# A change to a kernel

A Trainium2 kernel in raw Bass. Each change is traced through the code before it is run; then its result is given, and at the end why.

## The inputs

The reference program's inputs, by name, type and shape:

~~~text
x: float32 [4, 1024, 256]
ctx_1024: float32 [4, 77, 256]
mask_BxS2_bk0: bool [4, 77]
L0_attn_Wq: float32 [128, 256]
L0_attn_bq: float32 [128]
L0_attn_Wk: float32 [128, 256]
L0_attn_bk: float32 [128]
L0_attn_Wv: float32 [128, 256]
L0_attn_bv: float32 [128]
L0_attn_Wo: float32 [256, 128]
L0_attn_bo: float32 [256]
L0_xattn_w_q: float32 [256, 256]
L0_xattn_b_q: float32 [256]
L0_xattn_w_kv: float32 [256, 512]
L0_xattn_b_kv: float32 [512]
L0_xattn_w_out: float32 [256, 256]
L0_xattn_b_out: float32 [256]
L0_ffn_ln_g: float32 [256]
L0_ffn_ln_b: float32 [256]
L0_ffn_w1: float32 [1024, 256]
L0_ffn_w2: float32 [256, 1024]
L1_attn_Wq: float32 [256, 256]
L1_attn_bq: float32 [256]
L1_attn_Wk: float32 [256, 256]
L1_attn_bk: float32 [256]
L1_attn_Wv: float32 [256, 256]
L1_attn_bv: float32 [256]
L1_attn_Wo: float32 [256, 256]
L1_attn_bo: float32 [256]
L1_attn_conv_w: float32 [16, 16, 3]
L1_attn_conv_b: float32 [16]
L1_xattn_ln_x_g: float32 [256]
L1_xattn_ln_x_b: float32 [256]
L1_xattn_ln_l_g: float32 [256]
L1_xattn_ln_l_b: float32 [256]
L1_xattn_q_gamma: float32 [64]
L1_xattn_k_gamma: float32 [64]
L1_xattn_W_q: float32 [256, 256]
L1_xattn_W_kv: float32 [256, 512]
L1_xattn_W_out: float32 [256, 256]
L1_xattn_b_out: float32 [256]
L1_ffn_gate_w: float32 [8, 256]
L1_ffn_w_gate: float32 [8, 256, 352]
L1_ffn_w_up: float32 [8, 256, 352]
L1_ffn_w_down: float32 [8, 352, 256]
L1_ffn_sw_gate: float32 [256, 704]
L1_ffn_sw_up: float32 [256, 704]
L1_ffn_sw_down: float32 [704, 256]
~~~

## The kernel

This version passes the check below. Parts that the changes do not touch are left out, as marked.

~~~python
import math
from contextlib import ExitStack
import concourse.bass as bass
from concourse import mybir
F32 = mybir.dt.float32
F32R = mybir.dt.float32r
BF16 = mybir.dt.bfloat16
F16 = mybir.dt.float16
I32 = mybir.dt.int32
U32 = mybir.dt.uint32
ALU = mybir.AluOpType
ACT = mybir.ActivationFunctionType
# ... lines 13 to 203 left out
def stage_causal_attention(core, w):
# ... lines 205 to 227 left out
    with ExitStack() as ctx:
# ... lines 229 to 251 left out
        with nc.Block() as block:
# ... lines 253 to 266 left out
            def _(t):
                with t.Fori(0, B) as b:
# ... lines 269 to 320 left out
                    def project(j):
                        t.wait_ge(mixT_ready.sem, mixT_ready.at(TB * b + j + 1))
                        t.wait_ge(added.sem, added.at(TB * b + j))
                        t.matmul(out_at(j), mixT[j % 2][:], wo[:], start=True, stop=True).then_inc(projected.sem, 1)
                    for j in range(TB + 3):
# ... lines 326 to 331 left out
                        if 0 <= j - 3 < TB:
                            project(j - 3)
# ... lines 334 to 420 left out
def stage_context_attention(core, w):
# ... lines 422 to 425 left out
    U = DC * TB
# ... lines 427 to 461 left out
    with ExitStack() as ctx:
# ... lines 463 to 498 left out
        with nc.Block() as block:
# ... lines 500 to 547 left out
            def _(t):
# ... lines 549 to 595 left out
                def project(tile):
                    t.wait_ge(mixT_ready.sem, mixT_ready.at(tile + 1))
                    t.wait_ge(added.sem, added.at(tile))
                    for ch in range(DC):
                        last = t.matmul(out_bank, mixT[:, ch, :], wo[:, ch, :], start=ch == 0, stop=ch == DC - 1)
                    last.then_inc(projected.sem, 1)
# ... lines 602 to 627 left out
                for u in range(ALL + TAIL):
# ... lines 629 to 636 left out
                    if u >= 8 and u % 2 == 0:
                        filled_before(u)
                        project((u - 8) // 2)
# ... lines 640 to 743 left out
                def add(tile):
                    v.wait_ge(biased.sem, biased.at(4 * (tile // TB) + 4))
                    v.wait_ge(projected.sem, projected.at(tile + 1))
                    v.tensor_tensor(X[:, tile, :], out_bank, X[:, tile, :], ALU.add).then_inc(added.sem, 1)
# ... lines 748 to 1366 left out
                    def add(g):
                        for tile in range(4):
                            bank = (4 + tile) * BANK
                            v.wait_ge(summed.sem, summed.at(4 * g + tile + 1))
                            v.scalar_tensor_tensor(X[:, 4 * g + tile, :], PS[:, bank:bank + D], out2,
                                                   X[:, 4 * g + tile, :], ALU.mult, ALU.add)\
                                .then_inc(residual.sem, 1)
# ... lines 1374 to 1382 left out
def stage_conv_attention(core, w):
# ... lines 1384 to 1390 left out
    U = TB * H
    ALL = U * B
    PAIRS = U // 2
# ... lines 1394 to 1434 left out
    with ExitStack() as ctx:
# ... lines 1436 to 1481 left out
        with nc.Block() as block:
# ... lines 1483 to 1554 left out
            def _(t):
# ... lines 1556 to 1603 left out
                def project(b, k, groups):
                    t.wait_ge(normalized.sem, normalized.at(groups))
                    t.wait_ge(mixT_ready.sem, mixT_ready.at(4 * b + 4))
                    if k:
                        t.wait_ge(added.sem, added.at(4 * b + k))
                    for i in range(2):
                        for ch in range(DC):
                            last = t.matmul(back_bank[:, i * D:(i + 1) * D], turned_mix(b, 2 * k + i)[:, ch, :],
                                            wo[:, ch, :], start=ch == 0, stop=ch == DC - 1)
                    last.then_inc(projected.sem, 1)
# ... lines 1614 to 1647 left out
                for u in range(ALL + TAIL):
# ... lines 1649 to 1671 left out
                    if b and at in OUT_FILL:
                        project(b - 1, OUT_FILL[at], groups)
# ... lines 1674 to 1686 left out
            def _(a):
# ... lines 1688 to 1741 left out
                def values(b, side, part):
                    if part == 0:
                        a.wait_ge(v_ready.sem, v_ready.at(4 * b + 4))
                        if b:
                            a.wait_ge(mixed.sem, mixed.at(PAIRS * b - (0 if side else PAIRS // 2)))
# ... lines 1747 to 1857 left out
                def add(b, k):
                    rows = X[:, TB * b + 2 * k:TB * b + 2 * k + 2, :]
                    v.wait_ge(biased.sem, biased.at(4 * b + 4))
                    v.wait_ge(projected.sem, projected.at(4 * b + k + 1))
                    v.tensor_tensor(rows, back_bank.rearrange("p (i d) -> p i d", i=2), rows, ALU.add)\
                        .then_inc(added.sem, 1)
# ... lines 1864 to 1943 left out
    for i, k in enumerate(turned):
        k.passed(32 * len(range(i, PAIRS * B, 3)))
    mixed.passed(PAIRS * B)
# ... lines 1947 to 1952 left out
def stage_latent_attention(core, w):
# ... lines 1954 to 1956 left out
    U = H * TB
    PAIRS = U // 2
# ... lines 1959 to 1996 left out
    with ExitStack() as ctx:
# ... lines 1998 to 2189 left out
        with nc.Block() as block:
# ... lines 2191 to 2201 left out
            def _(t):
# ... lines 2203 to 2207 left out
                        last = t.transpose(bank(k)[:, q * P:(q + 1) * P], n.xn[:, 4 * half + q, ch * P:(ch + 1) * P],
                                           core.ident[:])
                    last.then_inc(n.turned.sem, 1)
                def multiply_qk(b, j):
                    t.wait_ge(n.xT_ready.sem, n.xT_ready.at(4 * b + 4))
                    if j >= 2:
                        t.wait_ge(raw_ready.sem, raw_ready.at(TB * b + j - 1))
                    for ch in range(DC):
                        last = t.matmul(bank(j % 2), n.xT[:, ch, j * P:(j + 1) * P], wqk[:, ch, :], start=ch == 0,
                                        stop=ch == DC - 1)
                    last.then_inc(qk_summed.sem, 1)
                def multiply_v(b, j):
                    if j < 2:
                        t.wait_ge(raw_ready.sem, raw_ready.at(TB * b + TB))
                    else:
                        t.wait_ge(v_left.sem, v_left.at(TB * b + j - 1))
                    for ch in range(DC):
                        last = t.matmul(bank(j % 2)[:, 0:D], n.xT[:, ch, j * P:(j + 1) * P], wv[:, ch, :],
                                        start=ch == 0, stop=ch == DC - 1)
                    last.then_inc(v_summed.sem, 1)
                def turn_qk(b, j):
                    t.wait_ge(unit_ready.sem, unit_ready.at(TB * b + j + 1))
                    t.wait_ge(probs_ready.sem, probs_ready.at(U * b))
                    if j >= 2:
                        t.wait_ge(qk_ready.sem, qk_ready.at(2 * (TB * b + j) - 2))
                    for part in range(2):
                        for h in range(H):
                            twice = unit[j % 2][:, part * H + h, :, :].rearrange("p a e -> p (a e)")
                            last = t.transpose(turned_qk(j, part)[:, h, :], twice, core.ident[:])
                    last.then_inc(qk_turned.sem, 1)
                def scores(b, u):
                    j, h = split(u)
                    g = U * b + u
                    if u == 0:
                        t.wait_ge(qk_ready.sem, qk_ready.at(2 * TB * (b + 1)))
                        t.wait_ge(v_left.sem, v_left.at(TB * (b + 1)))
                        t.wait_ge(cleared.sem, cleared.at(3))
                    if u >= 2:
                        t.wait_ge(probs_ready.sem, probs_ready.at(g - 1))
                    query = QS[:, h, j * P:(j + 1) * P]
                    for half in range(2):
                        cols = slice(half * HALF, (half + 1) * HALF)
                        t.matmul(scores_at(u)[:, cols], query, KH[:, h, cols], start=True, stop=False)
                        t.matmul(scores_at(u)[:, cols], query, KL[:, h, cols], start=False, stop=True)
                    t.matmul(scores_at(u)[:, S:W], query, ctx_KH[:, b, h, :], start=True, stop=False)
                    t.matmul(scores_at(u)[:, S:W], query, ctx_KL[:, b, h, :], start=False, stop=True)\
                        .then_inc(scored.sem, 1)
                def mix_values(b, p):
                    h, pair = p % H, PAIRS * b + p
                    if p == 0:
                        t.wait_ge(v_low.sem, v_low.at(TB * (b + 1)))
                    t.wait_ge(turned[2 * pair % 4].sem, unit_turned(2 * pair))
                    t.wait_ge(turned[(2 * pair + 1) % 4].sem, unit_turned(2 * pair + 1))
                    if p % 2 == 0:
                        t.wait_ge(mixT_ready.sem, mixT_ready.at(pair))
                    mix_bank = mix_at(pair)
                    def moving(part, k):
                        return probsT[pair % 3][:, part * KB + k, :, :].rearrange("p i q -> p (i q)")
                    for k in range(TB):
                        for part in range(2):
                            t.matmul(mix_bank, V[:, k, h, 0:2 * HD], moving(part, k), start=k + part == 0, stop=False)
                    for part in range(2):
                        t.matmul(mix_bank, ctx_values[:, b, h, 0:2 * HD], moving(part, TB)[0:Z, :], start=False,
                                 stop=False)
                    for k in range(TB):
                        for part in range(2):
                            t.matmul(mix_bank[part * HD:(part + 1) * HD, :], V[:, k, h, 2 * HD:3 * HD],
                                     moving(part, k), start=False, stop=False)
                    for part in range(2):
                        last = t.matmul(mix_bank[part * HD:(part + 1) * HD, :], ctx_values[:, b, h, 2 * HD:3 * HD],
                                        moving(part, TB)[0:Z, :], start=False, stop=True)
                    last.then_inc(mixed.sem, 1)
                def project(b, p):
                    pair = PAIRS * b + p
                    t.wait_ge(mixT_ready.sem, mixT_ready.at(pair + 1))
                    t.wait_ge(added.sem, added.at(2 * pair))
                    for i in range(2):
                        last = t.matmul(out_at(i), mixT[pair % 2][:, i, :], wo[:, p % H, :], start=True, stop=True)
                    last.then_inc(projected.sem, 1)
                def behind(b, u):
# ... lines 2288 to 2295 stand in the diff
                            behind(b - 1, U + s)
                        if s == 0:
                            for k in range(4):
                                turn_norm(b, k)
                        if s < TB:
                            multiply_qk(b, s)
                        elif s < TB + 4:
                            multiply_v(b, 2 * (s - TB))
                            multiply_v(b, 2 * (s - TB) + 1)
                        if 0 <= s - 3 < TB:
                            turn_qk(b, s - 3)
                    for u in range(U):
                        scores(b, u)
                        behind(b, u)
                for s in range(STEPS):
                    behind(B - 1, U + s)
            @block.gpsimd
            def _(g):
                for i in range(3):
                    g.memset(halves[i][:, :, W:WP], 0.0).then_inc(cleared.sem, 1)
                def invert(b, j):
                    g.wait_ge(sizes.sem, sizes.at(TB * b + j + 1))
                    g.tensor_scalar(floor[:, j, :], size[:, j, :], 1.0 / HD, RMS_FLOOR, ALU.mult, ALU.max)\
                        .then_inc(floored.sem, 1)
                    g.wait_ge(floored.sem, floored.at(TB * b + j + 1))
                    g.wait_ge(unit_ready.sem, unit_ready.at(TB * b))
                    g.tensor_tensor(inv[:, j, :], floor[:, j, :], core.minus_half[:, 0:G8], ALU.pow)\
                        .then_inc(inverse.sem, 1)
                def values_low(b, j):
                    g.wait_ge(v_middle.sem, v_middle.at(TB * b + j + 1))
                    g.tensor_tensor(V[:, j, :, 2 * HD:3 * HD], left[j % 2][:], V[:, j, :, HD:2 * HD], ALU.subtract)\
                        .then_inc(v_low.sem, 1)
                def add_bias(tile):
                    g.wait_ge(n.normed.sem, n.normed.at(tile + 1))
                    g.tensor_tensor(X[:, tile, :], X[:, tile, :], bo[:], ALU.add).then_inc(biased.sem, 1)
                def low(i):
                    g.wait_ge(probs_high.sem, probs_high.at(i + 1))
                    g.tensor_tensor(halves[i % 3][:, 1, 0:W], probs[i % 3][:], halves[i % 3][:, 0, 0:W], ALU.subtract)\
                        .then_inc(probs_low.sem, 1)
                def rstd_step(b, step):
                    at = n.pow_steps.at(6 * b + step)
                    var = n.mv[:, :, 1:2].rearrange("p t a -> p (t a)")
                    if step == 0:
                        g.wait_ge(n.normed.sem, n.normed.at(TB * b))
                        g.wait_ge(n.mv_done.sem, n.mv_done.at(TB * b + TB))
                        g.tensor_scalar(n.tmp[:], var, 1e-5, 1.0, ALU.add, ALU.mult).then_inc(n.pow_steps.sem, 1)
                        return
                    g.wait_ge(n.pow_steps.sem, at)
                    if step == 1:
                        g.tensor_tensor(n.tmp2[:], n.tmp[:], core.minus_half[:, 0:TB], ALU.pow)\
                            .then_inc(n.pow_steps.sem, 1)
                    if step == 2:
                        g.tensor_tensor(n.tmp[:], n.tmp2[:], n.tmp2[:], ALU.mult).then_inc(n.pow_steps.sem, 1)
                    if step == 3:
                        g.tensor_tensor(n.tmp3[:], n.tmp[:], var, ALU.mult).then_inc(n.pow_steps.sem, 1)
                    if step == 4:
                        g.tensor_scalar(n.tmp[:], n.tmp3[:], 1e-5, 1.0, ALU.add, ALU.mult)\
                            .then_inc(n.pow_steps.sem, 1)
                    if step == 5:
                        g.tensor_tensor(n.tmp3[:], n.tmp[:], core.minus_half[:, 0:TB], ALU.pow)\
                            .then_inc(n.pow_steps.sem, 1)
                    if step == 6:
                        g.tensor_tensor(n.rstd[:], n.tmp3[:], n.tmp2[:], ALU.mult).then_inc(n.rstd_ready.sem, 1)
                for b in range(B):
                    for s in range(STEPS):
                        if s < TB:
                            invert(b, s)
                            if b == 0:
                                add_bias(s)
                        if TB <= s < TB + 4:
                            values_low(b, 2 * (s - TB))
                            values_low(b, 2 * (s - TB) + 1)
                    for u in range(U):
                        low(U * b + u)
                        if b + 1 < B and 15 <= u < 22:
                            rstd_step(b + 1, u - 15)
                        if b + 1 < B and 23 <= u < 23 + TB:
                            add_bias(TB * (b + 1) + u - 23)
            @block.scalar
            def _(a):
# ... lines 2376 to 2398 left out
                def value_high(b, j):
                    a.wait_ge(v_summed.sem, v_summed.at(TB * b + j + 1))
                    a.wait_ge(mixed.sem, mixed.at(PAIRS * b))
# ... lines 2402 to 2423 left out
                def behind(b, u):
                    if u >= 8 and u % 4 == 0 and (u - 8) // 2 < PAIRS:
                        copy_mix(PAIRS * b + (u - 8) // 2)
                        copy_mix(PAIRS * b + (u - 8) // 2 + 1)
# ... lines 2428 to 2433 left out
                                move_norm(b, k)
                        if s < TB:
                            move_raw(b, s)
                        if TB <= s < TB + 4:
                            value_high(b, 2 * (s - TB))
                            value_high(b, 2 * (s - TB) + 1)
                        if 0 <= s - 3 < TB:
                            qk_copy(b, s - 3)
                        if TB <= s < TB + 4:
                            value_middle(b, 2 * (s - TB))
                            value_middle(b, 2 * (s - TB) + 1)
                    for u in range(U):
                        behind(b, u)
                        exps(U * b + u)
                        high(U * b + u)
                for s in range(STEPS):
                    behind(B - 1, U + s)
            @block.vector
            def _(v):
                def normalize_qk(b, j):
                    v.wait_ge(inverse.sem, inverse.at(TB * b + j + 1))
                    v.wait_ge(qk_turned.sem, qk_turned.at(TB * b + j - 1))
                    v.wait_ge(raw_ready.sem, raw_ready.at(TB * b + j + 1))
                    v.tensor_tensor(unit[j % 2][:], raw[j % 3][:].unsqueeze(2).to_broadcast([P, G8, 2, HD]),
                                    inv[:, j, :].unsqueeze(2).unsqueeze(3).to_broadcast([P, G8, 2, HD]), ALU.mult)\
                        .then_inc(unit_ready.sem, 1)
                def qk_low(b, j):
                    cols = slice(j * P, (j + 1) * P)
                    v.wait_ge(q_high.sem, q_high.at(TB * b + j + 1))
                    v.scalar_tensor_tensor(QS[HD:P, :, cols], turned_qk(j, 0)[HD:P], q_gamma[HD:P, 0:1],
                                           QS[HD:P, :, cols].bitcast(F32), ALU.mult, ALU.subtract)\
                        .then_inc(qk_ready.sem, 1)
                    v.wait_ge(k_high.sem, k_high.at(TB * b + j + 1))
                    v.scalar_tensor_tensor(KL[:, :, cols], turned_qk(j, 1), k_gamma[:, 0:1],
                                           KH[:, :, cols].bitcast(F32), ALU.mult, ALU.subtract)\
                        .then_inc(qk_ready.sem, 1)
                def add_squares(b, j):
                    v.wait_ge(squared.sem, squared.at(TB * b + j + 1))
                    v.tensor_reduce(size[:, j, :], square[:], AXIS.X, ALU.add).then_inc(sizes.sem, 1)
                def value_left(b, j):
                    v.wait_ge(v_high.sem, v_high.at(TB * b + j + 1))
                    v.wait_ge(v_low.sem, v_low.at(TB * b + j - 1))
                    v.tensor_tensor(left[j % 2][:], bank(j % 2)[:, 0:D].rearrange("p (h e) -> p h e", h=H),
                                    V[:, j, :, 0:HD], ALU.subtract).then_inc(v_left.sem, 1)
                def maximum(b, u):
                    g = U * b + u
                    v.wait_ge(scored.sem, scored.at(g + 1))
                    v.tensor_tensor(scores_at(u)[:, S:W], scores_at(u)[:, S:W], lowered[:, b, :], ALU.add)\
                        .then_inc(masked.sem, 1)
                    v.wait_ge(masked.sem, masked.at(g + 1))
                    v.tensor_reduce(own_neg_max[g % 2][:], scores_at(u), AXIS.X, ALU.max, negate=True)\
                        .then_inc(own_max.sem, 1)
                    v.wait_ge(own_max.sem, own_max.at(g + 1))
                    v.wait_ge(probs_ready.sem, probs_ready.at(g - 1))
                    v.tensor_scalar(neg_max[g % 2][:], own_neg_max[g % 2][:], LIFT, None, ALU.add)\
                        .then_inc(max_ready.sem, 1)
                def invert(pair):
                    v.wait_ge(probs_ready.sem, probs_ready.at(2 * pair + 2))
                    v.wait_ge(added.sem, added.at(2 * pair - 6))
                    v.reciprocal(inv_sum[pair % 4][:], sums[pair % 2][:]).then_inc(inverted.sem, 1)
                def add(pair):
                    b, p = pair // PAIRS, pair % PAIRS
                    v.wait_ge(projected.sem, projected.at(pair + 1))
                    v.wait_ge(inverted.sem, inverted.at(pair + 1))
                    v.wait_ge(biased.sem, biased.at(TB * (b + 1)))
                    v.wait_ge(added.sem, added.at(2 * pair))
                    for i in range(2):
                        tile = X[:, TB * b + 2 * (p // H) + i, :]
                        v.scalar_tensor_tensor(tile, out_at(i), inv_sum[pair % 4][:, i:i + 1], tile, ALU.mult,
                                               ALU.add).then_inc(added.sem, 1)
                def stats(b, tile):
                    v.wait_ge(n.mv_done.sem, n.mv_done.at(TB * b))
                    v.bn_stats(n.stats[:, tile, :], X[:, TB * b + tile, :]).then_inc(n.stats_done.sem, 1)
                def aggregate(b, tile):
                    v.wait_ge(n.normed.sem, n.normed.at(TB * b))
                    v.wait_ge(n.stats_done.sem, n.stats_done.at(TB * b + tile + 1))
                    v.bn_aggr(n.mv[:, tile, :], n.stats[:, tile, :]).then_inc(n.mv_done.sem, 1)
                def apply(b, tile):
                    v.wait_ge(n.turned.sem, n.turned.at(4 * b))
                    v.wait_ge(n.rstd_ready.sem, n.rstd_ready.at(b + 1))
# ... lines 2514 to 2523 stand in the diff
                            behind(b - 1, U + s)
                        if 0 <= s - 2 < TB:
                            normalize_qk(b, s - 2)
                        if TB <= s < TB + 4:
                            value_left(b, 2 * (s - TB))
                            value_left(b, 2 * (s - TB) + 1)
                        if 0 <= s - 3 < TB:
                            qk_low(b, s - 3)
                        if s < TB:
                            add_squares(b, s)
                    for u in range(U):
                        maximum(b, u)
                        behind(b, u)
                        if b + 1 < B and 8 <= u < 12:
                            stats(b + 1, 2 * u - 16)
                            stats(b + 1, 2 * u - 15)
                        if b + 1 < B and 11 <= u < 15:
                            aggregate(b + 1, 2 * u - 22)
                            aggregate(b + 1, 2 * u - 21)
                        if b + 1 < B and 22 <= u < 22 + TB:
                            apply(b + 1, u - 22)
                for s in range(STEPS):
                    behind(B - 1, U + s)
    n.done(B, True)
    cleared.passed(6)
    qk_ready.passed(2 * TILES)
    for k in (qk_summed, raw_ready, squared, sizes, floored, inverse, unit_ready, qk_turned, q_high, k_high, v_summed,
              v_high, v_left, v_middle, v_low, biased):
        k.passed(TILES)
    for k in (scored, masked, own_max, max_ready, probs_ready, probs_high, probs_low, added):
        k.passed(ALL)
    for k in turned:
        k.passed(16 * ALL // 4)
    for k in (mixed, inverted, mixT_ready, projected):
        k.passed(PAIRS * B)
def stage_expert_ffn(core, w, out):
    nc, PS, X = core.nc, core.PS, core.X
    c = core.count
    E, F = 8, 352
    FK = [P, P, F - 2 * P]
    SHARED = E
    ROUTED = 2 * NT + E - 1
    A0, R0, B0 = 0, NT, NT + ROUTED
    K = B0 + NT
    GU = DC * F
    NW = 2 * GU + 3 * D
    SCALE = 2.5
    EARLY = 3
    const_built = c("f_const_built")
    gate_in = c("f_gate_in")
    weight_in = [c(f"f_weight_in{i}") for i in range(E + 2)]
    weight_high = c("f_weight_high")
    weight_low = c("f_weight_low")
    saved = [c(f"f_saved{b}") for b in range(B)]
    stats_done, mv_done = c("f_stats_done"), c("f_mv_done")
    eps_added, rstd_ready = c("f_eps_added"), c("f_rstd_ready")
    normed = c("f_normed")
    turned, xT_ready = c("f_turned"), c("f_xT_ready")
    gated = c("f_gated")
    route = c("f_route_steps")
    route_exp = c("f_route_exp")
    ranked = c("f_ranked")
    spread = c("f_spread", False)
    rows_cleared = c("expert_rows_cleared")
    x_turned, x_high, x_low = c("f_x_turned"), c("f_x_high"), c("f_x_low")
    upped, silu_ready, product = c("f_upped"), c("f_silu"), c("f_product")
    h_turned, h_high, h_low = c("f_h_turned"), c("f_h_high"), c("f_h_low")
    downed = c("f_downed")
    a_added, y_kept, b_added, b_steps = c("f_a_added"), c("f_y_kept"), c("f_b_added"), c("f_b_steps")
    a_in, a_out = [c(f"f_a_in{i}") for i in range(3)], [c(f"f_a_out{i}") for i in range(3)]
    x_in, y_out = [c(f"f_x_in{i}") for i in range(3)], [c(f"f_y_out{i}") for i in range(2)]
    b_in, b_out = [c(f"f_b_in{i}") for i in range(3)], [c(f"f_b_out{i}") for i in range(3)]
    g_in = [c(f"f_g_in{i}", False) for i in range(4)]
    kept = nc.dram_tensor("f_kept_rows", (NT * P, D), F32, kind="Internal").ap()
    xs, ys = core.expert_rows, nc.dram_tensor("f_expert_out", (ROUTED * P, D), F32, kind="Internal").ap()
    result = out.rearrange("b s d -> (b s) d")
    def rows(dram, t):
        return dram[t * P:(t + 1) * P, :]
    with ExitStack() as ctx:
        base = (nc.sbuf_base + 31) // 32 * 32
# ... lines 2604 to 2646 left out
        before_f, before = tmp("before_f", [P, P]), tmp("before", [P, P], BF16)
# ... lines 2648 to 3142 left out
~~~

## The check

Each version is built for the chip and then run in the instruction-level simulator with its race detector on. The run must end, and the outputs must be finite and agree with the reference within bounds. A version can fail by a data race, a semaphore race, a deadlock, NaN or inf, wrong values, a read of memory that it has not written, or a refusal by the build. The simulator fills memory that was never written with NaN and refuses most reads of bytes that still belong to an earlier tile. The race detector takes semaphore waits and drains, with what follows from them, as order. Queue order serves between TensorE's matmuls and transposes, except in the row-tile case below; on another engine it does not order a compute instruction's write after an earlier compute instruction's read, whatever the distance. It also counts as data races, when nothing orders them, two engines on one PSUM bank and 32-partition quadrant, reads included; two matmuls from different row tiles of one tiling mode into one bank and quadrant; and two Pool instructions in which different Q7 cores both read or both write the same 16 partitions, the cores being counted from each operand's start partition. A wait on an engine's compute instruction covers its earlier compute instructions. Most reads of SBUF or PSUM bytes last written under another tensor's name are refused, padding included.

## Change 1, to the kernel above

~~~diff
--- before.py
+++ after.py
@@ -2288,8 +2288,8 @@
                     if u >= 7 and u % 4 == 3 and (u - 7) // 2 < PAIRS:
                         mix_values(b, (u - 7) // 2)
                         mix_values(b, (u - 7) // 2 + 1)
-                    if u >= 8 and u % 2 == 0 and (u - 8) // 2 < PAIRS:
-                        project(b, (u - 8) // 2)
+                    if u >= 9 and u % 2 and (u - 9) // 2 < PAIRS:
+                        project(b, (u - 9) // 2)
                 for b in range(B):
                     for s in range(STEPS):
                         if b:
@@ -2514,10 +2514,10 @@
                     v.tensor_scalar(n.xn[:, tile, :], X[:, TB * b + tile, :], n.mv[:, tile, 0:1],
                                     n.rstd[:, tile:tile + 1], ALU.subtract, ALU.mult).then_inc(n.normed.sem, 1)
                 def behind(b, u):
+                    if u >= 10 and u % 2 == 0 and (u - 10) // 2 < PAIRS:
+                        add(PAIRS * b + (u - 10) // 2)
                     if u >= 2 and u % 2 == 0 and (u - 2) // 2 < PAIRS:
                         invert(PAIRS * b + (u - 2) // 2)
-                    if u >= 9 and u % 2 and (u - 9) // 2 < PAIRS:
-                        add(PAIRS * b + (u - 9) // 2)
                 for b in range(B):
                     for s in range(STEPS):
                         if b:
~~~

### Trace

1. Hunk 1 (TensorE `behind`): `project(b, p)` moves from u = 8+2p to u = 9+2p; touches `mixT[pair % 2]`, `out_at(i)`, `projected`, waits `mixT_ready`, `added`. Hunk 2 (VectorE `behind`): `add(pair)` moves from u = 9+2p to u = 10+2p and now stands before `invert`; touches `out_at`, `inv_sum[pair % 4]`, `X`, `added`, `inverted`. No operand or shape changes.

2. Sizes. `G8` is q and k over H heads, and the `TB + 4` steps of two values give TB = 8; H = 4 fits, so U = 32 and PAIRS = 16. Old project: u = 8..38; new: 9..39. Old add: 9..39; new: 10..40.
Does the last add fall off the tail? u = 40 is s = 8. STEPS is left out, but `TB <= s < TB + 4` must run `value_left(b, 7)` at s = 11, so STEPS is at least 12. All 16 pairs run, and `added` still reaches 32 per batch, matching `added` in `passed(ALL)`.

3. `inv_sum` slots. Vector u = 10: `add(0)`, then `invert(4)`, which waits `added.at(2 * pair - 6)` = `added.at(2)`. Would the old order hang? `invert(4)` ahead of `add(0)` would wait for increments behind it on its own queue; the swap prevents that. Middle: u = 20 runs `add(5)` (increments 11, 12), then `invert(9)` waiting `added.at(12)`. Last: u = 32 runs `add(11)`, then `invert(15)` waiting 24. `invert(4)` writes slot 0 after the read by `add(0)`, ordered by that wait. `add(0)` waits `inverted.at(1)`, produced at u = 2.

4. `out_at`. `project(1)` at TensorE u = 11 waits `added.at(2)`, from Vector u = 10. `add(0)` there waits `projected.at(1)`, from TensorE u = 9. Write, read and rewrite remain ordered by `projected` and `added`; the bank is never handed over without a wait.

5. TensorE order changes: old was mix(0,1), P0, P1, mix(2,3), P2, P3; new is mix(0,1)@7, P0@9, mix(2,3)@11, P1@11, P2@13, mix(4,5)@15, P3@15. Is the new overlap a bank conflict? The mix bank can be rewritten after `mixT_ready.at(pair)`; at pair 2 this says copies 0 and 1 are done. In the old order mix(2,3) could already overlap `add(1)` reading `out_at`, and P0 could overlap the copy of pair 1, so a shared bank would already have been an unordered conflict. Scores likewise already overlapped adds with no wait on `added`. The shifted lines create no new pair of engines on a bank from what is printed.

6. `mixT` slots. P1 reads `mixT[1]` at u = 11, and `copy_mix(3)` at Scalar u = 12 rewrites it. Is it ordered? The old order had P1 before mix(2,3), so `mixed` would cover P1. Now mix(2,3) precedes P1, so only a wait on `projected` closes this. The body of `copy_mix` is left out. The chain through the previous exps reaches scores(11), not P1. This is an open point: it needs `projected` of at least 2 before copy 3.

7. Deadlock, assuming such a wait. Copy 3 at Scalar u = 12 needs P1 at TensorE u = 11; that needs scores(11), whose `probs_ready.at(g - 1)` is exps(9), plus `added.at(2)` from Vector u = 10, plus copy 1 at Scalar u = 8. None needs Scalar u = 12. Generally P_p at 9+2p needs exps(7+2p), add(p-1) at Vector 8+2p, and a copy at Scalar no later than 8+2p ahead of exps(8+2p). For even p, copies p and p+1 need mix at 7+2p and P_(p-1) at 7+2p. mix(p) needs copies finished at Scalar 4+2p. The chain always goes to earlier work.

8. Could `invert` now be late for the rewriting of `sums`? invert(4) stays at u = 10 but sits behind add(0), hence P0 and copy 0 at Scalar u = 8. The next use of sums slot 0 is unit 12. `invert(4)` itself needs `probs_ready.at(10)`, exps(9). Nothing there needs exps(12).

9. Tail. TensorE s = 7 starts with P15: it needs copy 15 at Scalar s = 4 and `added.at(30)` from add(14) at Vector s = 6, which needs P14 at TensorE s = 5. Vector s = 5 before it needs turn_qk(2) and multiply_qk(5), both at TensorE s = 5. Vector s = 8 add(15) needs P15 only, then continues with normalize_qk(6). No cycle. `value_high` waits `mixed.at(PAIRS * b)`, whose last increment stays at s = 3.

10. `X`. add(pair) waits `added.at(2 * pair)`, so head sums on one tile stay ordered; stats and apply at u = 8..29 use batch b + 1, which no add of batch b touches. Semaphore increments keep one engine and order.

11. Weighing. Every printed wait keeps its meaning and the swap in Vector `behind` resolves the one self-wait. The riskiest access is the copy of pair 3 into `mixT[1]` against P1; its line is not printed, and a missing `projected` wait would be a data race. Waits here are often written out even where a longer chain implies them: `normalize_qk` waits `raw_ready` besides `inverse`. The printed code shows no fault, so a pass is forecast, with a race in `mixT` as the main alternative.

Verdict before the run: it passes the check (chance of passing: 72 in 100).

### Result

The version passed the check. It also gave the right result on a Trainium2 chip.

## Why change 1 passed

A near version deadlocked:

~~~text
DeadlockException: Deadlock detected!
simulate(): machine quiescent with 43 timeline(s) still parked — deadlock:
  core 0 I-34890: parked on SemWait { wait: SyncWait { sync_type: semaphore, id: 137, ant_name: Some("probs_low"), wait_mode: sem_ge_imm, wait_value: Some(76), wait_reg: None }, receive_overhead_ns: 0 }
  core 0 I-35593: parked on SemWait { wait: SyncWait { sync_type: semaphore, id: 146, ant_name: Some("added"), wait_mode: sem_ge_imm, wait_value: Some(66), wait_reg: None }, receive_overhead_ns: 29 }
  core 0 I-39563: parked on SemWait { wait: SyncWait { sync_type: semaphore, id: 136, ant_name: Some("probs_high"), wait_mode: se
~~~

From that version to this one:

~~~diff
--- before.py
+++ after.py
@@ -2515,8 +2515,8 @@
                                     n.rstd[:, tile:tile + 1], ALU.subtract, ALU.mult).then_inc(n.normed.sem, 1)
                 def behind(b, u):
+                    if u >= 10 and u % 2 == 0 and (u - 10) // 2 < PAIRS:
+                        add(PAIRS * b + (u - 10) // 2)
                     if u >= 2 and u % 2 == 0 and (u - 2) // 2 < PAIRS:
                         invert(PAIRS * b + (u - 2) // 2)
-                    if u >= 10 and u % 2 == 0 and (u - 10) // 2 < PAIRS:
-                        add(PAIRS * b + (u - 10) // 2)
                 for b in range(B):
                     for s in range(STEPS):
~~~

The weak place is Vector's `behind`. `invert(pair)` waits `added.at(2 * pair - 6)`, and only `add`, on the same Vector queue, increments `added`. At u = 10, `invert(4)` needs `added.at(2)`, the two increments of `add(0)`. The passing version calls `add` first, so they are issued ahead of that wait. In the unchanged kernel `add(0)` ran at u = 9, one trip earlier.

The near version differs only in placing `add` after `invert`. `invert(4)` then waits for an instruction queued behind it. The message shows a wait on "added" for 66. That is likely `added.at(2)` over a base of 64. The message does not name the engine; TensorE's `project(1)` waits for the same value. The "probs_low" wait for 76 fits the same base: 64 + 12, the twelfth unit, which needs `maximum(11)`, behind the stuck `invert(4)`.

The deciding rule comes from the code: a queue's wait must not depend on an increment issued later on that queue. The Trainium skill states that VectorE's queue is strict FIFO. The passing version also gave the right result on the chip; the near version's chip behaviour is not run.

The trace in hindsight. The forecast was right. Step 3 decided it: it found the self-wait and closed it by the swap, with the counts 2, 12 and 24 correct on recount. One false statement is in step 9: "add(15) needs P15 only". `add` also waits `inverted.at(pair + 1)`, `biased.at(TB * (b + 1))` and `added.at(2 * pair)`. Those are met by earlier work, so no cycle follows. Step 6 is too narrow in saying that only a wait on `projected` closes the `mixT` question: `add(1)` waits `projected.at(2)`, so a wait on `added.at(3)` would order the copy as well.

Steps 6 and 7 rested on the left-out `copy_mix`. The simulator pass reports no race on `mixT` and no deadlock there, though it does not show which wait orders `copy_mix(3)` after `project(1)`. Step 8's `exps` body and step 2's STEPS were also not printed.

To carry over. When a call is moved to a later trip of a software-pipelined loop, check each wait on its semaphore in the same engine's queue: at the first trip that needs the increment, the incrementing call must be issued before that wait.
